# A change to a kernel

A Trainium2 kernel in raw Bass. Each change is traced through the code before it is run; then its result is given, and at the end why.

## The inputs

From the reference program:

~~~python
kernel_name = 'mk_adj_resnorm_d4_adj_64_a9a1d7'
~~~

The reference program's inputs, by name, type and shape:

~~~text
x: float32 [8, 2048, 64]
adj: float32 [2048, 2048]
L0_gnn_embedding: float32 [2048, 16]
L0_gnn_weight: float32 [16, 3, 64, 64]
L0_gnn_bias: float32 [16, 64]
L1_gnn_net_params: float32 [8192]
L2_gnn_weight_self: float32 [64, 64]
L2_gnn_weight_neighbor: float32 [64, 64]
L2_gnn_bias: float32 [64]
L3_gnn_weight: float32 [320, 64]
L3_gnn_bias: float32 [64]
~~~

## The kernel

This version passes the check below. Parts that the changes do not touch are left out, as marked.

~~~python
from contextlib import ExitStack
import concourse.bass as bass
from concourse import mybir
F32 = mybir.dt.float32
F32R = mybir.dt.float32r
BF16 = mybir.dt.bfloat16
I32 = mybir.dt.int32
ALU = mybir.AluOpType
ACT = mybir.ActivationFunctionType
AX = mybir.AxisListType
P = 128
N = 2048
NT = N // P
NC = 4
C = 64
DE = 16
NCH = 4
EPS = 1e-5
NRING = 6
class Queue:
    def __init__(self, name):
        self.name = name
        self.count = 0
        self.waited = {}
        self.ops = []
    def wait(self, *tokens):
        for sem, value in tokens:
            if self.waited.get(sem, 0) < value:
                self.waited[sem] = value
                self.ops.append((None, sem, value))
    def do(self, fn):
        self.ops.append((fn, None, 0))
    def sig(self, fn):
        self.count += 1
        self.ops.append((fn, self.name, 1))
        return (self.name, self.count)
    def onward(self):
        q = Queue(self.name)
        q.count = self.count
        q.waited = dict(self.waited)
        return q
    def replay(self, eng, sems):
        for fn, sem, value in self.ops:
            if fn is None:
                eng.wait_ge(sems[sem], value)
            elif sem is None:
                fn(eng)
            else:
                fn(eng).then_inc(sems[sem], value)
class Loads(Queue):
    def __init__(self, name, counts=None):
        super().__init__(name)
        self.counts = dict(counts or {})
    def dma(self, sem, dst, src):
        self.counts[sem] = self.counts.get(sem, 0) + 16
        self.ops.append((lambda e: e.dma_start(dst, src), sem, 16))
        return (sem, self.counts[sem])
    def onward(self):
        q = Loads(self.name, self.counts)
        q.waited = dict(self.waited)
        return q
class Slot:
    def __init__(self, ap, sem=None):
        self.ap = ap
        self.sem = sem
        self.free = []
class Ring:
    def __init__(self, slots):
        self.slots = list(slots)
        self.taken = []
    def get(self):
        for s in self.taken:
            if s.free is not None:
                self.taken.remove(s)
                self.slots.append(s)
        s = self.slots.pop(0)
        waits, s.free = s.free, None
        self.taken.append(s)
        return s, waits
class Lane:
    def __init__(self, n):
# ... lines 82 to 85 left out
        self.nat_r = [[] for _ in range(NC)]
# ... lines 87 to 92 left out
        self.ready = False
def mm(out, lhsT, rhs, start, stop):
    return lambda e: e.matmul(out, lhsT, rhs, start=start, stop=stop)
def tr(out, src, ident):
    return lambda e: e.transpose(out, src, ident)
def act(out, src, fn, **kw):
    return lambda e: e.activation(out, src, fn, **kw)
def cp(out, src):
    return lambda e: e.copy(out, src)
def tt(out, a, b, op):
    return lambda e: e.tensor_tensor(out, a, b, op)
def ts(out, a, s1, s2, op0, op1=ALU.bypass, **kw):
    return lambda e: e.tensor_scalar(out, a, s1, s2, op0, op1, **kw)
def stt(out, a, s, b, op0, op1):
    return lambda e: e.scalar_tensor_tensor(out, a, s, b, op0, op1)
def red(out, src, op):
    return lambda e: e.tensor_reduce(out, src, axis=AX.X, op=op)
def gnn_stack(nc, xn, xt, a, at, emb, embt, b0, w01, w2, wbd, bias, eye, out, zd, y1d):
    ctx = ExitStack()
    with ctx:
        def sb(name, shape, dt, c=ctx):
            return c.enter_context(nc.sbuf_tensor(name, shape, dt))
        B = sb("B", [P, NT, N], F32R)
        xs = [sb(f"xs{i}", [P, 2, NT, P], F32R) for i in range(2)]
        nat = [sb(f"nat{i}", [P, N], F32) for i in range(2)]
        rrep = sb("rrep", [P, N], F32)
        ring_t = sb("ring", [P, NRING, 512], F32)
        glo = sb("glo", [P, 512], F32R)
        identb = sb("identb", [P, P], BF16)
        identf = sb("identf", [P, P], F32)
        onesf = sb("onesf", [P, P], F32)
        r = sb("r", [P, NT], F32)
        cnt = sb("cnt", [P, 2, NT], F32)
        sml = sb("sml", [P, 2, NC, 4, 8], F32)
        epst = sb("epst", [P, 1], F32)
        bad = sb("bad", [P, 1], F32)
        flag = sb("flag", [1, 1], I32)
        bias_t = sb("bias", [P, 2, C], F32)
        with ExitStack() as scope:
            mb = [sb(f"mb{i}", [P, N], BF16, scope) for i in range(2)]
        with ExitStack() as scope:
            Tw = sb("Tw", [P, 4, DE * C], F32R, scope)
        stg = [sb(f"stg{i}", [P, N], F32) for i in range(2)]
        with ExitStack() as scope:
            embn = sb("embn", [P, NT, DE], F32, scope)
            b0n = sb("b0n", [P, NT, C], F32, scope)
        W = sb("W", [P, 9, P], F32)
        ps = ctx.enter_context(nc.psum_tensor("ps", [P, 8, 512], F32))
        sems = {}
        names = ["pe", "act", "dve", "pool", "c", "w", "b0", "wl", "xin0", "xin1",
                 "z0", "z1", "out0", "out1", "a0", "a1", "a2"] + [f"ring{i}" for i in range(NRING)]
        for n in names:
            sems[n] = ctx.enter_context(nc.semaphore("s_" + n))
        pe, ac, dv, po, sp = Queue("pe"), Queue("act"), Queue("dve"), Queue("pool"), Loads("sp")
        def ch(t, c):
            return t[:, c * 512:(c + 1) * 512]
        def groups(t, c):
            return ch(t, c).rearrange("p (g k) -> p g k", k=C)
        def split(ln, src, written, read, relu=False):
            x = xs[ln.n]
            for c in range(NC):
                hi, lo = (x[:, i, 4 * c:4 * c + 4, :].rearrange("p t k -> p (t k)") for i in range(2))
                s = ch(src, c)
                ac.wait(*written[c], *ln.xs_read)
                t_hi = ac.sig(act(hi, s, ACT.Relu) if relu else cp(hi, s))
                dv.wait(t_hi, *written[c], *ln.xs_read)
                if relu:
                    t_lo = dv.sig(stt(lo, s, 0.0, hi.bitcast(F32), ALU.max, ALU.subtract))
                else:
                    t_lo = dv.sig(tt(lo, s, hi.bitcast(F32), ALU.subtract))
                ln.xs_ready[c] = [t_hi, t_lo]
                read[c] = [t_hi, t_lo]
        def passes(ln, c, bank, general):
            x = xs[ln.n]
            for m in range(NT):
                pe.wait(*ln.xs_ready[m // 4])
                end = m == NT - 1 and not general
                pe.do(mm(bank, x[:, 0, m, :], B[:, m, c * 512:(c + 1) * 512], m == 0, False))
                last = mm(bank, x[:, 1, m, :], B[:, m, c * 512:(c + 1) * 512], False, end)
                if not end:
                    pe.do(last)
            if general:
                for m in range(NT):
                    g, g_free = ring.get()
                    sp.wait(*g_free)
                    t_in = sp.dma(g.sem, g.ap, at[m * P:(m + 1) * P, c * 512:(c + 1) * 512])
                    dv.wait(t_in, *glo_read)
                    t_lo = dv.sig(tt(glo[:], g.ap, B[:, m, c * 512:(c + 1) * 512].bitcast(F32), ALU.subtract))
                    g.free = [t_lo]
                    pe.wait(t_lo)
                    last = mm(bank, x[:, 0, m, :], glo[:], False, m == NT - 1)
                    glo_read[:] = [pe.sig(last)]
                return glo_read[0]
            return pe.sig(last)
        t_x0 = sp.dma("xin0", nat[0][:], xn[0])
        abuf = [rrep, nat[1], nat[0]]
        t_a = [sp.dma("a0", rrep[:], a[0:P, :])]
        sp.dma("c", identf[:], eye)
        sp.dma("c", embn[:], emb)
        t_const = sp.dma("c", bias_t[:], bias)
        t_a.append(sp.dma("a1", nat[1][:], a[P:2 * P, :]))
        w01s = ring_t[:, 0:2, :].rearrange("p a b -> p (a b)")
        w2s = ring_t[:, 2:4, :].rearrange("p a b -> p (a b)")
        sp.dma("w", w01s, w01)
        t_w = sp.dma("w", w2s, w2)
        t_eps = dv.sig(lambda e: e.memset(epst[:], EPS))
        t_ones = dv.sig(lambda e: e.memset(onesf[:], 1.0))
        dv.wait(t_const)
        t_identb = dv.sig(lambda e: e.tensor_copy(identb[:], identf[:]))
        first = Lane(0)
        first.nat_w = [[t_x0]] * NC
        split(first, nat[0], first.nat_w, first.nat_r)
        a_read = [[], [], [tok for toks in first.nat_r for tok in toks]]
        sp.wait(*a_read[2])
        t_a.append(sp.dma("a2", nat[0][:], a[2 * P:3 * P, :]))
        trb = [Slot(ps[:, 2 + i, :].bitcast(BF16).rearrange("p (m n) -> p m n", n=P)) for i in range(2)]
        mb_read = [[], []]
        t_B = []
        for t in range(NT):
            src, m = abuf[t % 3], mb[t % 2]
            dv.wait(t_a[t])
            t_max = dv.sig(red(r[:, t:t + 1], src[:], ALU.max))
            dv.wait(*mb_read[t % 2])
            t_c0 = dv.sig(ts(m[:], src[:], 0.0, 0.0, ALU.is_equal, ALU.add, accum_out=cnt[:, 0, t:t + 1]))
            dv.wait(t_max, t_c0)
            t_m = dv.sig(ts(m[:], src[:], r[:, t:t + 1], 0.0, ALU.is_equal, ALU.add,
                            accum_out=cnt[:, 1, t:t + 1]))
            a_read[t % 3] = [t_m]
            if t + 3 < NT:
                sp.wait(t_m)
                t_a.append(sp.dma(f"a{t % 3}", src[:], a[(t + 3) * P:(t + 4) * P, :]))
            pe.wait(t_m, t_identb)
            for h in range(2):
                pe.wait(*trb[h].free)
                for k in range(8):
                    last = tr(trb[h].ap[:, k, :], m[:, (8 * h + k) * P:(8 * h + k + 1) * P], identb[:])
                    if k < 7:
                        pe.do(last)
                t_tr = pe.sig(last)
                ac.wait(t_tr)
                t_cp = ac.sig(cp(B[:, 8 * h:8 * h + 8, t * P:(t + 1) * P], trb[h].ap))
                trb[h].free = [t_cp]
            mb_read[t % 2] = [t_tr]
            t_B.append(t_cp)
            if t % 4 == 3:
                pe.wait(t_cp)
                t_first = passes(first, t // 4, ps[:, 4 + t // 4, :], False)
        dv.wait(t_m)
        t_1 = dv.sig(tt(cnt[:, 0, :], cnt[:, 0, :], cnt[:, 1, :], ALU.add))
        dv.wait(t_1)
        t_2 = dv.sig(ts(cnt[:, 0, :], cnt[:, 0, :], float(N), None, ALU.not_equal))
        t_3 = dv.sig(ts(cnt[:, 1, :], r[:], 0.0, None, ALU.is_le))
        dv.wait(t_2, t_3)
        t_4 = dv.sig(tt(cnt[:, 0, :], cnt[:, 0, :], cnt[:, 1, :], ALU.max))
        dv.wait(t_4)
        t_bad = dv.sig(red(bad[:], cnt[:, 0, :], ALU.add))
        pe.wait(t_bad, t_ones)
        t_sum = pe.sig(mm(ps[:, 0, 0:1], onesf[:], bad[:], True, True))
        dv.wait(t_sum)
        t_flag = dv.sig(lambda e: e.tensor_copy(flag[:], ps[0:1, 0, 0:1]))
        for q in (pe, ac, dv, po, sp):
            q.wait(t_flag)
        base = (pe, ac, dv, po, sp)
        ways = {}
        for general in (False, True):
            pe, ac, dv, po, sp = (q.onward() for q in base)
            L = [Lane(0), Lane(1)]
            L[0].xs_ready = list(first.xs_ready)
            L[0].xs_read = [t_first]
            for ln in L:
                ln.nat_r = [a_read[1] + a_read[2] for _ in range(NC)]
            glo_read = []
            ring_slots = [Slot(ring_t[:, i, :], f"ring{i}") for i in range(NRING)]
            tmp = Slot(ring_t[:, 0:2, :].rearrange("p a b -> p (a b)").rearrange("p (d o) -> p d o", o=C))
            pair = [Slot(ps[:, 4 + 2 * i:6 + 2 * i, :]) for i in range(2)]
            pbank = Ring([Slot(ps[:, i, :]) for i in range(2)])
            pbank.slots[0].free = [t_flag]
            nbank = Ring([Slot(ps[:, 2 + i, :]) for i in range(2)])
            for i in range(2):
                nbank.slots[i].free = list(trb[i].free)
            ring = Ring(ring_slots[4:6])
            dv.wait(t_w)
            t_1 = dv.sig(tt(w01s[0:C, :], w01s[0:C, :], w2s[0:C, :], ALU.subtract))
            dv.wait(t_1)
            t_2 = dv.sig(ts(w2s, w2s, 2.0, None, ALU.mult))
            ac.wait(t_1, t_2, *mb_read[0], *mb_read[1])
            t_h0 = ac.sig(cp(Tw[:, 0, :], w01s))
            t_h2 = ac.sig(cp(Tw[:, 2, :], w2s))
            dv.wait(t_h0, t_h2, *mb_read[0], *mb_read[1])
            t_l0 = dv.sig(tt(Tw[:, 1, :], w01s, Tw[:, 0, :].bitcast(F32), ALU.subtract))
            t_Tw = dv.sig(tt(Tw[:, 3, :], w2s, Tw[:, 2, :].bitcast(F32), ALU.subtract))
            for i in range(4):
                ring_slots[i].free = [t_l0, t_Tw]
            tmp.free = [t_l0]
            t_Tw = [t_h0, t_h2, t_l0, t_Tw]
            ring = Ring(ring_slots[2:6])
            bt, bt_free = ring.get()
            sp.wait(*bt_free)
            t_b = sp.dma(bt.sem, bt.ap[0:DE, 0:C], b0)
            t_b0n = []
            for c in range(NC):
                g, g_free = ring.get()
                sp.wait(*g_free)
                t_e = sp.dma(g.sem, g.ap[0:DE, :], embt[:, c * 512:(c + 1) * 512])
                nb, nb_free = nbank.get()
                pe.wait(t_e, t_b, *nb_free)
                for k in range(4):
                    last = mm(nb.ap[:, k * C:(k + 1) * C], g.ap[0:DE, k * P:(k + 1) * P], bt.ap[0:DE, 0:C], True, True)
                    if k < 3:
                        pe.do(last)
                t_p = pe.sig(last)
                g.free = [t_p]
                ac.wait(t_p)
                t_p = ac.sig(cp(b0n[:, 4 * c:4 * c + 4, :].rearrange("p t o -> p (t o)"), nb.ap[:, 0:4 * C]))
                nb.free = [t_p]
                t_b0n.append(t_p)
            bt.free = [t_p]
            if general:
                dv.wait(t_flag)
                t_r = dv.sig(lambda e: e.memset(r[:], 1.0))
                for m in range(NT):
                    for c in range(NC):
                        g, g_free = ring.get()
                        sp.wait(*g_free)
                        t_in = sp.dma(g.sem, g.ap, at[m * P:(m + 1) * P, c * 512:(c + 1) * 512])
                        ac.wait(t_in, t_first)
                        t_Bg = ac.sig(cp(B[:, m, c * 512:(c + 1) * 512], g.ap))
                        g.free = [t_Bg]
                pe.wait(t_Bg)
                dv.wait(t_Bg)
                t_spec = [passes(L[0], c, ps[:, 4 + c, :], True) for c in range(NC)]
                L[0].xs_read = [t_spec[-1]]
            else:
                t_r = t_m
                t_spec = [t_first] * NC
            t_rrep = []
            for c in range(NC):
                g, g_free = ring.get()
                dv.wait(t_r, *g_free)
                for k in range(4):
                    t_d = dv.sig(ts(g.ap[:, k * P:(k + 1) * P], identf[:], r[:, 4 * c + k:4 * c + k + 1], None, ALU.mult))
                nb, nb_free = nbank.get()
                pe.wait(t_d, *nb_free)
                t_p = pe.sig(mm(nb.ap, onesf[:], g.ap, True, True))
                g.free = [t_p]
                ac.wait(t_p, *a_read[0])
                t_p = ac.sig(cp(ch(rrep, c), nb.ap))
                nb.free = [t_p]
                t_rrep.append(t_p)
            def scaled(c, bank, t_prod, dst, dst_free):
                dv.wait(t_prod, t_rrep[c], *dst_free)
                t_y = dv.sig(tt(dst, bank.ap, ch(rrep, c), ALU.mult))
                bank.free = [t_y]
                return t_y
            def four(nb, waits, pairs):
                pe.wait(*waits)
                for k in range(4):
                    for i, (src, w) in enumerate(pairs):
                        last = mm(nb.ap[:, k * P:(k + 1) * P], src[:, k * P:(k + 1) * P], w,
                                  i == 0, i == len(pairs) - 1)
                        if k < 3 or i < len(pairs) - 1:
                            pe.do(last)
                return pe.sig(last)
            def turned(nb, waits, src):
                pe.wait(*waits)
                for k in range(4):
                    last = tr(nb.ap[:, k * P:(k + 1) * P], src[:, k * P:(k + 1) * P], identf[:])
                    if k < 3:
                        pe.do(last)
                return pe.sig(last)
            def centre(ln, c):
# ... lines 364 to 366 left out
                t_s = dv.sig(red(s[:, 0, :], v, ALU.add))
                dv.wait(t_s)
                t_s = dv.sig(ts(s[:, 1, :], s[:, 0, :], 1.0 / C, None, ALU.mult))
                dv.wait(t_s)
                t_v = dv.sig(tt(v, v, s[:, 1, :].unsqueeze(2).to_broadcast([P, 8, C]), ALU.subtract))
                q, q_free = ring.get()
                ac.wait(t_v, *q_free)
                t_q = ac.sig(act(q.ap, ch(nat[ln.n], c), ACT.Square))
                ln.nat_w[c] = [t_v]
                ln.norm[c] = (q, t_q)
            def deviate(ln, c):
                q, t_q = ln.norm[c]
                s = sml[:, ln.n, c]
                dv.wait(t_q)
                t_s = dv.sig(red(s[:, 2, :], q.ap.rearrange("p (g k) -> p g k", k=C), ALU.add))
                q.free = [t_s]
                ac.wait(t_s, t_eps)
                ln.norm[c] = ac.sig(act(s[:, 3, :], s[:, 2, :], ACT.Sqrt, scale=1.0 / C, bias=epst[:, 0:1]))
            def normed(ln, c):
                v = groups(nat[ln.n], c)
                s = sml[:, ln.n, c]
                dv.wait(ln.norm[c])
                t_s = dv.sig(lambda e: e.reciprocal(s[:, 0, :], s[:, 3, :]))
                dv.wait(t_s, *ln.nat_w[c])
                ln.nat_w[c] = [dv.sig(tt(v, v, s[:, 0, :].unsqueeze(2).to_broadcast([P, 8, C]), ALU.mult))]
            def after_y1(ln, j, c, y, t_y):
                sp.wait(t_y)
                t_out = sp.dma(y.sem, y1d[j, :, c * 512:(c + 1) * 512], y.ap)
                ln.y1_out = (ln.y1_out + [t_out])[-NC:]
                nb, nb_free = nbank.get()
                t_t = turned(nb, [t_y, *nb_free], y.ap)
                y.free = [t_out, t_t]
                ac.wait(t_t, *ln.nat_r[c])
                t_c = ac.sig(cp(ch(nat[ln.n], c), nb.ap))
                nb.free = [t_c]
                ln.nat_w[c] = [t_c]
            def after_y2(ln, j, c, y, t_y):
                ln.nat_w[c] = [t_y]
            def after_3(ln, j, c, y, t_y):
                nb, nb_free = nbank.get()
                t_p = four(nb, [t_y, t_W, *nb_free], [(y.ap, W[:, 0, :])])
                y.free = [t_p]
                ac.wait(t_p, *ln.stg_r[c])
                t_c = ac.sig(cp(ch(stg[ln.n], c), nb.ap))
                nb.free = [t_c]
                ln.stg_w[c] = [t_c]
            def after_4(ln, j, c, y, t_y):
                nb, nb_free = nbank.get()
                t_p = four(nb, [t_y, t_W, *nb_free], [(y.ap, W[:, 1, :])])
                y.free = [t_p]
                v = ch(nat[ln.n], c)
                dv.wait(t_p, *ln.nat_w[c], *ln.nat_r[c])
                t_v = dv.sig(stt(v, nb.ap, 0.0, v, ALU.max, ALU.add))
                nb.free = [t_v]
                ln.nat_w[c] = [t_v]
            def crossed(ln, c, y, t_y, w_x, w_y, b):
# ... lines 423 to 428 left out
                nb.free = [t_x]
                po.wait(t_t, *ln.nat_w[c], *ln.nat_r[c])
                g = groups(nat[ln.n], c)
                t_b = po.sig(tt(g, g, bias_t[:, b, :].unsqueeze(1).to_broadcast([P, 8, C]), ALU.add))
                nb, nb_free = nbank.get()
                t_p = four(nb, [t_x, t_y, t_W, *nb_free], [(xT.ap, w_x), (y, w_y)])
                xT.free = [t_p]
                dv.wait(t_p, t_b)
                t_v = dv.sig(tt(v, nb.ap, v, ALU.add))
                nb.free = [t_v]
                ln.nat_w[c] = [t_v]
                return t_p
            def after_5(ln, j, c, y, t_y):
                y.free = [crossed(ln, c, y.ap, t_y, W[:, 2, :], W[:, 3, :], 0)]
            def after_6(ln, j, c, y, t_y):
                nb, nb_free = nbank.get()
                t_t = turned(nb, [t_y, *nb_free], y.ap)
                ac.wait(t_t, *ln.stg_r[c])
                t_c = ac.sig(cp(ch(stg[ln.n], c), nb.ap))
                nb.free = [t_c]
                ln.stg_w[c] = [t_c]
                y.free = [t_t, crossed(ln, c, y.ap, t_y, W[:, 4, :], W[:, 5, :], 1)]
            def after_7(ln, j, c, y, t_y):
                nb, nb_free = nbank.get()
                t_p = four(nb, [t_y, t_W, *nb_free], [(y.ap, W[:, 6, :])])
                y.free = [t_p]
                v = ch(nat[ln.n], c)
                dv.wait(t_p, *ln.nat_w[c], *ln.nat_r[c])
                t_v = dv.sig(tt(v, nb.ap, v, ALU.add))
                nb.free = [t_v]
                ln.nat_w[c] = [t_v]
            def phase(ln, j, after, norm, given=None):
                for c in range(NC):
                    if given is None:
                        bank, bank_free = pbank.get()
                        pe.wait(*bank_free)
                        t_prod = passes(ln, c, bank.ap, general)
                        ln.xs_read = [t_prod]
                    else:
                        bank, t_prod = given[c]
                    if c > 0:
                        after(ln, j, *late)
                        if norm:
                            if c > 1:
                                deviate(ln, c - 2)
                            centre(ln, c - 1)
                            if c > 1:
                                normed(ln, c - 2)
                    if after is after_y2:
                        y, y_free = Slot(ch(nat[ln.n], c)), ln.nat_r[c]
                    else:
                        y, y_free = ring.get()
                    late = (c, y, scaled(c, bank, t_prod, y.ap, y_free))
                    if given is None:
                        yield
                after(ln, j, *late)
                if norm:
                    deviate(ln, 2)
                    centre(ln, 3)
                    normed(ln, 2)
                    deviate(ln, 3)
                    normed(ln, 3)
                yield
            def per_node(ln, j):
# ... lines 493 to 497 left out
                def prepare(c, q):
                    lo_p, hi_p = slice(C * q, C * q + C), slice(C - C * q, 2 * C - C * q)
                    if q == 0:
                        for i in range(2):
                            S = st[:, 4 + 2 * (c % 2) + i, :]
                            a_, b_ = slice(C * i, C * i + C), slice(C - C * i, 2 * C - C * i)
                            ac.wait(*ln.nat_w[c], *s_read[c % 2])
                            t_h = ac.sig(cp(S[a_, :], ch(nat[n], c)[a_, :]))
                            dv.wait(t_h, *ln.nat_w[c], *s_read[c % 2])
                            t_l = dv.sig(tt(S[b_, :], ch(nat[n], c)[a_, :], S[a_, :].bitcast(F32), ALU.subtract))
                            ready[c, i] = [t_h, t_l]
                        ln.nat_r[c] = ready[c, 0] + ready[c, 1]
                    g, g_free = ring.get()
                    sp.wait(*g_free, *ln.y1_out)
                    sp.dma(g.sem, g.ap[0:C, :], xt[2 * j + q, :, c * 512:(c + 1) * 512])
                    t_in = sp.dma(g.sem, g.ap[C:P, :], y1d[j, C * q:C * q + C, c * 512:(c + 1) * 512])
                    H, Lo = st[:, 2 * q, :], st[:, 2 * q + 1, :]
                    ac.wait(t_in, *hl_read[q])
                    t_h = ac.sig(cp(H, g.ap))
                    dv.wait(t_h, *hl_read[q])
                    t_l = dv.sig(tt(Lo, g.ap, H.bitcast(F32), ALU.subtract))
                    g.free = [t_h, t_l]
                    ready[c, q] += [t_h, t_l]
                prepare(0, 0)
                yield
                for u in range(2 * NC):
                    c, q = u // 2, u % 2
                    if u + 1 < 2 * NC:
                        prepare((u + 1) // 2, (u + 1) % 2)
                    H, Lo, S = st[:, 2 * q, :], st[:, 2 * q + 1, :], st[:, 4 + 2 * (c % 2) + q, :]
                    pe.wait(*ready[c, q], *t_Tw)
                    for k in range(4):
                        pr = pair[k % 2]
                        pe.wait(*pr.free)
                        cols = slice(k * P, (k + 1) * P)
                        for h in range(2):
                            w = slice(512 * h, 512 * h + 512)
                            seq = [(H, 0), (H, 1), (Lo, 0), (S, 2), (S, 3)]
                            for i, (src, wi) in enumerate(seq):
                                last = mm(pr.ap[:, h, :], src[:, cols], Tw[:, wi, w], i == 0, i == 4)
                                if h == 0 or i < 4:
                                    pe.do(last)
                        t_T = pe.sig(last)
                        t = 4 * c + k
                        dv.wait(t_T, *tmp.free)
                        T = pr.ap.rearrange("p h (d o) -> p (h d) o", o=C)
                        t_s = dv.sig(tt(tmp.ap, T, embn[:, t, :].unsqueeze(2).to_broadcast([P, DE, C]), ALU.mult))
                        pr.free = [t_s]
                        dv.wait(t_s, *ln.nat_r[c])
                        t_a_ = dv.sig(red(nat[n][:, t * P + q * C:t * P + q * C + C],
                                          tmp.ap.rearrange("p d o -> p o d"), ALU.add))
                        tmp.free = [t_a_]
                    hl_read[q] = [t_T]
                    ln.xs_read = [t_T]
                    if q == 1:
                        s_read[c % 2] = [t_T]
                        g, g_free = ring.get()
                        sp.wait(*g_free)
                        t_in = sp.dma(g.sem, g.ap, xn[j, :, c * 512:(c + 1) * 512])
                        po.wait(t_in, t_a_)
                        t_v = po.sig(tt(ch(nat[n], c), ch(nat[n], c), g.ap, ALU.add))
                        g.free = [t_v]
                        v = ch(nat[n], c).rearrange("p (t q o) -> p t q o", q=2, o=C)
                        po.wait(t_v, t_b0n[c])
                        t_v = po.sig(tt(v, v, b0n[:, 4 * c:4 * c + 4, :].unsqueeze(2).to_broadcast([P, 4, 2, C]), ALU.add))
                        ln.nat_w[c] = [t_v]
                    elif c > 0:
                        if c > 1:
                            deviate(ln, c - 2)
                        centre(ln, c - 1)
                        if c > 1:
                            normed(ln, c - 2)
                    yield
                deviate(ln, 2)
                centre(ln, 3)
# ... lines 573 to 575 left out
                yield
            def chunk(ln, src, sem):
                for toks in ln.nat_r + ln.nat_w:
                    sp.wait(*toks)
                t_in = sp.dma(sem, nat[ln.n][:], src)
                ln.nat_w = [[t_in]] * NC
                ln.nat_w = [list(w) for w in ln.nat_w]
                split(ln, nat[ln.n], ln.nat_w, ln.nat_r)
            def lane(ln):
                n = ln.n
                for j in (n, n + 2):
                    given = None
                    if j == 0:
                        given = [(Slot(ps[:, 4 + c, :]), t_spec[c]) for c in range(NC)]
                    else:
                        chunk(ln, xn[j], f"xin{n}")
                        yield
                    yield from phase(ln, j, after_y1, False, given)
                    if given:
                        for i in range(2):
                            pair[i].free = given[2 * i][0].free + given[2 * i + 1][0].free
                    split(ln, nat[n], ln.nat_w, ln.nat_r)
                    yield
                    yield from phase(ln, j, after_y2, False)
                    yield from per_node(ln, j)
                    if j < 2:
                        for c in range(NC):
                            sp.wait(*ln.nat_w[c])
                            t_z = sp.dma(f"z{j}", zd[j, :, c * 512:(c + 1) * 512], ch(nat[n], c))
                        ln.nat_r = [[t_z] for _ in range(NC)]
                        ln.spilled = [t_z]
                ln.ready = True
                while not all(x.ready for x in L) or t_W is None:
                    yield
                for j in (n + 2, n):
                    if j < 2:
                        sp.wait(*ln.spilled)
                        chunk(ln, zd[j], f"z{j}")
                    else:
                        split(ln, nat[n], ln.nat_w, ln.nat_r)
                    yield
                    yield from phase(ln, j, after_3, False)
                    split(ln, stg[n], ln.stg_w, ln.stg_r, relu=True)
                    yield
                    yield from phase(ln, j, after_4, True)
                    split(ln, nat[n], ln.nat_w, ln.nat_r)
                    yield
# ... lines 623 to 636 left out
            while gens:
# ... lines 638 to 642 left out
                if t_W is None and all(ln.ready for ln in L):
                    t_l0 = [pair[0].free[0], pair[1].free[0], *L[0].xs_read, *L[1].xs_read] + [
                        tok for ln in L for toks in ln.nat_w for tok in toks]
                    sp.wait(*t_l0)
                    t_in = sp.dma("wl", W[:], wbd)
                    dv.wait(t_in)
                    dv.sig(tt(W[:, 6, :], W[:, 6, :], W[:, 8, :], ALU.add))
                    t_1 = dv.sig(tt(W[:, 5, :], W[:, 5, :], W[:, 7, :], ALU.add))
                    dv.wait(t_1)
                    t_1 = dv.sig(tt(W[:, 4, :], W[:, 4, :], W[:, 6, :], ALU.subtract))
                    dv.wait(t_1)
                    t_W = dv.sig(ts(W[:, 6, :], W[:, 6, :], 2.0, None, ALU.mult))
                    for ln in L:
                        ln.stg_r = [list(t_l0) for _ in range(NC)]
                    for s in ring_slots[0:2]:
                        s.free = list(tmp.free)
                    ring.slots += ring_slots[0:2]
                    for i, banks in enumerate((pbank, nbank)):
                        for k in range(2):
                            s = Slot(ps[:, 4 + 2 * i + k, :])
                            s.free = list(pair[i].free)
                            banks.slots.append(s)
            for ln in L:
                sp.wait(*ln.done)
            ways[general] = (pe, ac, dv, po, sp)
        with nc.Block() as block:
            def emit(eng, i):
                base[i].replay(eng, sems)
                v = eng.value_load(flag[0:1, 0:1], min_val=0, max_val=N)
                with eng.If(v == 0):
                    ways[False][i].replay(eng, sems)
                with eng.Else():
                    ways[True][i].replay(eng, sems)
            @block.tensor
            def _(eng):
                emit(eng, 0)
            @block.scalar
            def _(eng):
                emit(eng, 1)
            @block.vector
            def _(eng):
                emit(eng, 2)
            @block.gpsimd
            def _(eng):
                emit(eng, 3)
            @block.sync
            def _(eng):
                emit(eng, 4)
def kernel(**inputs):
# ... lines 692 to 695 left out
    x, adj = f["x"], f["adj"]
    def diag(w):
        z = np.zeros((P, P), w.dtype)
        z[:C, :C] = w
        z[C:, C:] = w
        return z
# ... lines 702 to 721 left out
    args = [nc.dram_tensor("in_" + k, v.shape, F32, kind="ExternalInput").ap() for k, v in arrays.items()]
    args.append(nc.dram_tensor("out", (NCH, P, N), F32, kind="ExternalOutput").ap())
    args.append(nc.dram_tensor("zd", (2, P, N), F32).ap())
    args.append(nc.dram_tensor("y1d", (NCH, P, N), F32).ap())
# ... lines 726 to 729 left out
~~~

## The check

Each version is built for the chip and then run in the instruction-level simulator with its race detector on. The run must end, and the outputs must be finite and agree with the reference within bounds. A version can fail by a data race, a semaphore race, a deadlock, NaN or inf, wrong values, a read of memory that it has not written, or a refusal by the build. The simulator fills memory that was never written with NaN and refuses most reads of bytes that still belong to an earlier tile.

## Change 1, to the kernel above

~~~diff
--- before.py
+++ after.py
@@ -103,8 +103,8 @@
     return lambda e: e.tensor_tensor(out, a, b, op)
 def ts(out, a, s1, s2, op0, op1=ALU.bypass, **kw):
     return lambda e: e.tensor_scalar(out, a, s1, s2, op0, op1, **kw)
-def stt(out, a, s, b, op0, op1):
-    return lambda e: e.scalar_tensor_tensor(out, a, s, b, op0, op1)
+def stt(out, a, s, b, op0, op1, **kw):
+    return lambda e: e.scalar_tensor_tensor(out, a, s, b, op0, op1, **kw)
 def red(out, src, op):
     return lambda e: e.tensor_reduce(out, src, axis=AX.X, op=op)
 def gnn_stack(nc, xn, xt, a, at, emb, embt, b0, w01, w2, wbd, bias, eye, out, zd, y1d):
@@ -122,7 +122,8 @@
         identf = sb("identf", [P, P], F32)
         onesf = sb("onesf", [P, P], F32)
         r = sb("r", [P, NT], F32)
-        cnt = sb("cnt", [P, 2, NT], F32)
+        cnt = sb("cnt", [P, NT], F32)
+        neg = sb("neg", [P, NT], F32)
         sml = sb("sml", [P, 2, NC, 4, 8], F32)
         epst = sb("epst", [P, 1], F32)
         bad = sb("bad", [P, 1], F32)
@@ -130,17 +131,19 @@
         bias_t = sb("bias", [P, 2, C], F32)
         with ExitStack() as scope:
             mb = [sb(f"mb{i}", [P, N], BF16, scope) for i in range(2)]
+            astg = sb("astg", [P, N], F32, scope)
         with ExitStack() as scope:
             Tw = sb("Tw", [P, 4, DE * C], F32R, scope)
         stg = [sb(f"stg{i}", [P, N], F32) for i in range(2)]
         with ExitStack() as scope:
             embn = sb("embn", [P, NT, DE], F32, scope)
-            b0n = sb("b0n", [P, NT, C], F32, scope)
+            b0t = sb("b0t", [DE, C], F32, scope)
+            ring_x = sb("ring_x", [P, 2, 512], F32, scope)
         W = sb("W", [P, 9, P], F32)
         ps = ctx.enter_context(nc.psum_tensor("ps", [P, 8, 512], F32))
         sems = {}
         names = ["pe", "act", "dve", "pool", "c", "w", "b0", "wl", "xin0", "xin1",
-                 "z0", "z1", "out0", "out1", "a0", "a1", "a2"] + [f"ring{i}" for i in range(NRING)]
+                 "z0", "z1", "out0", "out1", "a0", "a1", "a2"] + [f"ring{i}" for i in range(NRING + 2)]
         for n in names:
             sems[n] = ctx.enter_context(nc.semaphore("s_" + n))
         pe, ac, dv, po, sp = Queue("pe"), Queue("act"), Queue("dve"), Queue("pool"), Loads("sp")
@@ -185,43 +188,45 @@
                 return glo_read[0]
             return pe.sig(last)
         t_x0 = sp.dma("xin0", nat[0][:], xn[0])
-        abuf = [rrep, nat[1], nat[0]]
-        t_a = [sp.dma("a0", rrep[:], a[0:P, :])]
+        abuf = [nat[1], astg, nat[0]]
+        t_a = [sp.dma("a0", abuf[0][:], a[0:P, :]), sp.dma("a1", abuf[1][:], a[P:2 * P, :])]
         sp.dma("c", identf[:], eye)
         sp.dma("c", embn[:], emb)
+        sp.dma("c", b0t[:], b0)
         t_const = sp.dma("c", bias_t[:], bias)
-        t_a.append(sp.dma("a1", nat[1][:], a[P:2 * P, :]))
-        w01s = ring_t[:, 0:2, :].rearrange("p a b -> p (a b)")
-        w2s = ring_t[:, 2:4, :].rearrange("p a b -> p (a b)")
-        sp.dma("w", w01s, w01)
-        t_w = sp.dma("w", w2s, w2)
-        t_eps = dv.sig(lambda e: e.memset(epst[:], EPS))
-        t_ones = dv.sig(lambda e: e.memset(onesf[:], 1.0))
-        dv.wait(t_const)
-        t_identb = dv.sig(lambda e: e.tensor_copy(identb[:], identf[:]))
+        t_ones = po.sig(lambda e: e.memset(onesf[:], 1.0))
+        t_eps = po.sig(lambda e: e.memset(epst[:], EPS))
+        po.wait(t_const)
+        t_identb = po.sig(lambda e: e.tensor_copy(identb[:], identf[:]))
         first = Lane(0)
         first.nat_w = [[t_x0]] * NC
         split(first, nat[0], first.nat_w, first.nat_r)
         a_read = [[], [], [tok for toks in first.nat_r for tok in toks]]
         sp.wait(*a_read[2])
         t_a.append(sp.dma("a2", nat[0][:], a[2 * P:3 * P, :]))
+        w01s = ring_t[:, 0:2, :].rearrange("p a b -> p (a b)")
+        w2s = ring_t[:, 2:4, :].rearrange("p a b -> p (a b)")
+        sp.dma("w", w01s, w01)
+        t_w = sp.dma("w", w2s, w2)
         trb = [Slot(ps[:, 2 + i, :].bitcast(BF16).rearrange("p (m n) -> p m n", n=P)) for i in range(2)]
         mb_read = [[], []]
-        t_B = []
+        diag = Slot(ring_t[:, 4, :])
+        rbank = [Slot(ps[:, i, :]) for i in range(2)]
+        t_rrep = []
         for t in range(NT):
             src, m = abuf[t % 3], mb[t % 2]
+            ac.wait(t_a[t], *mb_read[t % 2])
+            t_S = ac.sig(act(m[:], src[:], ACT.Sign))
             dv.wait(t_a[t])
             t_max = dv.sig(red(r[:, t:t + 1], src[:], ALU.max))
-            dv.wait(*mb_read[t % 2])
-            t_c0 = dv.sig(ts(m[:], src[:], 0.0, 0.0, ALU.is_equal, ALU.add, accum_out=cnt[:, 0, t:t + 1]))
-            dv.wait(t_max, t_c0)
-            t_m = dv.sig(ts(m[:], src[:], r[:, t:t + 1], 0.0, ALU.is_equal, ALU.add,
-                            accum_out=cnt[:, 1, t:t + 1]))
-            a_read[t % 3] = [t_m]
+            dv.wait(t_max, t_S)
+            t_c = dv.sig(stt(src[:], src[:], r[:, t:t + 1], m[:], ALU.is_equal, ALU.not_equal,
+                             accum_out=cnt[:, t:t + 1]))
+            a_read[t % 3] = [t_c]
             if t + 3 < NT:
-                sp.wait(t_m)
+                sp.wait(t_c)
                 t_a.append(sp.dma(f"a{t % 3}", src[:], a[(t + 3) * P:(t + 4) * P, :]))
-            pe.wait(t_m, t_identb)
+            pe.wait(t_S, t_identb)
             for h in range(2):
                 pe.wait(*trb[h].free)
                 for k in range(8):
@@ -232,24 +237,33 @@
                 ac.wait(t_tr)
                 t_cp = ac.sig(cp(B[:, 8 * h:8 * h + 8, t * P:(t + 1) * P], trb[h].ap))
                 trb[h].free = [t_cp]
-            mb_read[t % 2] = [t_tr]
-            t_B.append(t_cp)
+            mb_read[t % 2] = [t_tr, t_c]
             if t % 4 == 3:
+                c = t // 4
                 pe.wait(t_cp)
-                t_first = passes(first, t // 4, ps[:, 4 + t // 4, :], False)
-        dv.wait(t_m)
-        t_1 = dv.sig(tt(cnt[:, 0, :], cnt[:, 0, :], cnt[:, 1, :], ALU.add))
-        dv.wait(t_1)
-        t_2 = dv.sig(ts(cnt[:, 0, :], cnt[:, 0, :], float(N), None, ALU.not_equal))
-        t_3 = dv.sig(ts(cnt[:, 1, :], r[:], 0.0, None, ALU.is_le))
-        dv.wait(t_2, t_3)
-        t_4 = dv.sig(tt(cnt[:, 0, :], cnt[:, 0, :], cnt[:, 1, :], ALU.max))
+                t_first = passes(first, c, ps[:, 4 + c, :], False)
+                po.wait(t_max, t_const, *diag.free)
+                for k in range(4):
+                    t_d = po.sig(ts(diag.ap[:, k * P:(k + 1) * P], identf[:], r[:, 4 * c + k:4 * c + k + 1], None, ALU.mult))
+                pe.wait(t_d, t_ones, *rbank[c % 2].free)
+                t_p = pe.sig(mm(rbank[c % 2].ap, onesf[:], diag.ap, True, True))
+                diag.free = [t_p]
+                ac.wait(t_p)
+                t_p = ac.sig(cp(ch(rrep, c), rbank[c % 2].ap))
+                rbank[c % 2].free = [t_p]
+                t_rrep.append(t_p)
+        dv.wait(t_c)
+        t_2 = dv.sig(ts(neg[:], r[:], 0.0, None, ALU.is_le))
+        dv.wait(t_2)
+        t_4 = dv.sig(tt(cnt[:], cnt[:], neg[:], ALU.add))
         dv.wait(t_4)
-        t_bad = dv.sig(red(bad[:], cnt[:, 0, :], ALU.add))
-        pe.wait(t_bad, t_ones)
+        t_bad = dv.sig(red(bad[:], cnt[:], ALU.add))
+        pe.wait(t_bad, t_ones, *rbank[0].free)
         t_sum = pe.sig(mm(ps[:, 0, 0:1], onesf[:], bad[:], True, True))
         dv.wait(t_sum)
-        t_flag = dv.sig(lambda e: e.tensor_copy(flag[:], ps[0:1, 0, 0:1]))
+        t_some = dv.sig(ts(bad[0:1, :], ps[0:1, 0, 0:1], 0.5, None, ALU.is_ge))
+        dv.wait(t_some)
+        t_flag = dv.sig(lambda e: e.tensor_copy(flag[:], bad[0:1, :]))
         for q in (pe, ac, dv, po, sp):
             q.wait(t_flag)
         base = (pe, ac, dv, po, sp)
@@ -262,54 +276,24 @@
             for ln in L:
                 ln.nat_r = [a_read[1] + a_read[2] for _ in range(NC)]
             glo_read = []
-            ring_slots = [Slot(ring_t[:, i, :], f"ring{i}") for i in range(NRING)]
-            tmp = Slot(ring_t[:, 0:2, :].rearrange("p a b -> p (a b)").rearrange("p (d o) -> p d o", o=C))
+            slots = [Slot(ring_t[:, i, :], f"ring{i}") for i in range(NRING)]
+            slots += [Slot(ring_x[:, i, :], f"ring{NRING + i}") for i in range(2)]
+            tmp = [Slot(ring_t[:, 2 * i:2 * i + 2, :].rearrange("p a b -> p (a b)").rearrange(
+                "p (d o) -> p d o", o=C)) for i in range(2)]
+            slots[4].free = list(diag.free)
             pair = [Slot(ps[:, 4 + 2 * i:6 + 2 * i, :]) for i in range(2)]
             pbank = Ring([Slot(ps[:, i, :]) for i in range(2)])
             pbank.slots[0].free = [t_flag]
+            pbank.slots[1].free = list(rbank[1].free)
             nbank = Ring([Slot(ps[:, 2 + i, :]) for i in range(2)])
             for i in range(2):
                 nbank.slots[i].free = list(trb[i].free)
-            ring = Ring(ring_slots[4:6])
-            dv.wait(t_w)
-            t_1 = dv.sig(tt(w01s[0:C, :], w01s[0:C, :], w2s[0:C, :], ALU.subtract))
-            dv.wait(t_1)
-            t_2 = dv.sig(ts(w2s, w2s, 2.0, None, ALU.mult))
-            ac.wait(t_1, t_2, *mb_read[0], *mb_read[1])
-            t_h0 = ac.sig(cp(Tw[:, 0, :], w01s))
-            t_h2 = ac.sig(cp(Tw[:, 2, :], w2s))
-            dv.wait(t_h0, t_h2, *mb_read[0], *mb_read[1])
-            t_l0 = dv.sig(tt(Tw[:, 1, :], w01s, Tw[:, 0, :].bitcast(F32), ALU.subtract))
-            t_Tw = dv.sig(tt(Tw[:, 3, :], w2s, Tw[:, 2, :].bitcast(F32), ALU.subtract))
-            for i in range(4):
-                ring_slots[i].free = [t_l0, t_Tw]
-            tmp.free = [t_l0]
-            t_Tw = [t_h0, t_h2, t_l0, t_Tw]
-            ring = Ring(ring_slots[2:6])
-            bt, bt_free = ring.get()
-            sp.wait(*bt_free)
-            t_b = sp.dma(bt.sem, bt.ap[0:DE, 0:C], b0)
-            t_b0n = []
-            for c in range(NC):
-                g, g_free = ring.get()
-                sp.wait(*g_free)
-                t_e = sp.dma(g.sem, g.ap[0:DE, :], embt[:, c * 512:(c + 1) * 512])
-                nb, nb_free = nbank.get()
-                pe.wait(t_e, t_b, *nb_free)
-                for k in range(4):
-                    last = mm(nb.ap[:, k * C:(k + 1) * C], g.ap[0:DE, k * P:(k + 1) * P], bt.ap[0:DE, 0:C], True, True)
-                    if k < 3:
-                        pe.do(last)
-                t_p = pe.sig(last)
-                g.free = [t_p]
-                ac.wait(t_p)
-                t_p = ac.sig(cp(b0n[:, 4 * c:4 * c + 4, :].rearrange("p t o -> p (t o)"), nb.ap[:, 0:4 * C]))
-                nb.free = [t_p]
-                t_b0n.append(t_p)
-            bt.free = [t_p]
+            ring = Ring(slots[4:])
+            t_spec = [t_first] * NC
             if general:
-                dv.wait(t_flag)
-                t_r = dv.sig(lambda e: e.memset(r[:], 1.0))
+                dv.wait(t_rrep[-1])
+                t_r = dv.sig(lambda e: e.memset(rrep[:], 1.0))
+                t_scale = [t_r] * NC
                 for m in range(NT):
                     for c in range(NC):
                         g, g_free = ring.get()
@@ -323,24 +307,24 @@
                 t_spec = [passes(L[0], c, ps[:, 4 + c, :], True) for c in range(NC)]
                 L[0].xs_read = [t_spec[-1]]
             else:
-                t_r = t_m
-                t_spec = [t_first] * NC
-            t_rrep = []
-            for c in range(NC):
-                g, g_free = ring.get()
-                dv.wait(t_r, *g_free)
-                for k in range(4):
-                    t_d = dv.sig(ts(g.ap[:, k * P:(k + 1) * P], identf[:], r[:, 4 * c + k:4 * c + k + 1], None, ALU.mult))
-                nb, nb_free = nbank.get()
-                pe.wait(t_d, *nb_free)
-                t_p = pe.sig(mm(nb.ap, onesf[:], g.ap, True, True))
-                g.free = [t_p]
-                ac.wait(t_p, *a_read[0])
-                t_p = ac.sig(cp(ch(rrep, c), nb.ap))
-                nb.free = [t_p]
-                t_rrep.append(t_p)
+                t_scale = t_rrep
+            def layer0_weights():
+                room = mb_read[0] + mb_read[1] + a_read[1]
+                dv.wait(t_w)
+                t_1 = dv.sig(tt(w01s[0:C, :], w01s[0:C, :], w2s[0:C, :], ALU.subtract))
+                dv.wait(t_1)
+                t_2 = dv.sig(ts(w2s, w2s, 2.0, None, ALU.mult))
+                ac.wait(t_1, t_2, *room)
+                t_h0 = ac.sig(cp(Tw[:, 0, :], w01s))
+                t_h2 = ac.sig(cp(Tw[:, 2, :], w2s))
+                dv.wait(t_h0, t_h2, *room)
+                t_l0 = dv.sig(tt(Tw[:, 1, :], w01s, Tw[:, 0, :].bitcast(F32), ALU.subtract))
+                t_l2 = dv.sig(tt(Tw[:, 3, :], w2s, Tw[:, 2, :].bitcast(F32), ALU.subtract))
+                tmp[0].free, tmp[1].free = [t_l0], [t_l2]
+                t_Tw[:] = [t_h0, t_h2, t_l0, t_l2]
+            t_Tw = []
             def scaled(c, bank, t_prod, dst, dst_free):
-                dv.wait(t_prod, t_rrep[c], *dst_free)
+                dv.wait(t_prod, t_scale[c], *dst_free)
                 t_y = dv.sig(tt(dst, bank.ap, ch(rrep, c), ALU.mult))
                 bank.free = [t_y]
                 return t_y
@@ -518,6 +502,12 @@
                     t_l = dv.sig(tt(Lo, g.ap, H.bitcast(F32), ALU.subtract))
                     g.free = [t_h, t_l]
                     ready[c, q] += [t_h, t_l]
+                def gather(at_, tm, t_s):
+                    dv.wait(t_s, *ln.nat_r[at_ // 512])
+                    t_g = dv.sig(red(nat[n][:, at_:at_ + C], tm.ap[:, 0:8, :].rearrange("p d o -> p o d"), ALU.add))
+                    tm.free = [t_g]
+                    return t_g
+                pending = None
                 prepare(0, 0)
                 yield
                 for u in range(2 * NC):
@@ -539,14 +529,18 @@
                                     pe.do(last)
                         t_T = pe.sig(last)
                         t = 4 * c + k
-                        dv.wait(t_T, *tmp.free)
+                        tm = tmp[k % 2]
+                        dv.wait(t_T, *tm.free)
                         T = pr.ap.rearrange("p h (d o) -> p (h d) o", o=C)
-                        t_s = dv.sig(tt(tmp.ap, T, embn[:, t, :].unsqueeze(2).to_broadcast([P, DE, C]), ALU.mult))
+                        t_s = dv.sig(tt(tm.ap, T, embn[:, t, :].unsqueeze(2).to_broadcast([P, DE, C]), ALU.mult))
                         pr.free = [t_s]
-                        dv.wait(t_s, *ln.nat_r[c])
-                        t_a_ = dv.sig(red(nat[n][:, t * P + q * C:t * P + q * C + C],
-                                          tmp.ap.rearrange("p d o -> p o d"), ALU.add))
-                        tmp.free = [t_a_]
+                        po.wait(t_s)
+                        t_s = po.sig(tt(tm.ap[:, 0:8, :], tm.ap[:, 0:8, :], tm.ap[:, 8:16, :], ALU.add))
+                        if pending:
+                            t_acc = gather(*pending)
+                        pending = (t * P + q * C, tm, t_s)
+                    t_acc = gather(*pending)
+                    pending = None
                     hl_read[q] = [t_T]
                     ln.xs_read = [t_T]
                     if q == 1:
@@ -554,12 +548,25 @@
                         g, g_free = ring.get()
                         sp.wait(*g_free)
                         t_in = sp.dma(g.sem, g.ap, xn[j, :, c * 512:(c + 1) * 512])
-                        po.wait(t_in, t_a_)
+                        po.wait(t_in, t_acc)
                         t_v = po.sig(tt(ch(nat[n], c), ch(nat[n], c), g.ap, ALU.add))
                         g.free = [t_v]
+                        g, g_free = ring.get()
+                        sp.wait(*g_free)
+                        t_in = sp.dma(g.sem, g.ap[0:DE, :], embt[:, c * 512:(c + 1) * 512])
+                        nb, nb_free = nbank.get()
+                        pe.wait(t_in, t_const, *nb_free)
+                        for k in range(4):
+                            last = mm(nb.ap[:, k * C:(k + 1) * C], g.ap[0:DE, k * P:(k + 1) * P], b0t[:], True, True)
+                            if k < 3:
+                                pe.do(last)
+                        t_b = pe.sig(last)
+                        g.free = [t_b]
                         v = ch(nat[n], c).rearrange("p (t q o) -> p t q o", q=2, o=C)
-                        po.wait(t_v, t_b0n[c])
-                        t_v = po.sig(tt(v, v, b0n[:, 4 * c:4 * c + 4, :].unsqueeze(2).to_broadcast([P, 4, 2, C]), ALU.add))
+                        b0n = nb.ap[:, 0:4 * C].rearrange("p (t o) -> p t o", o=C)
+                        dv.wait(t_v, t_b)
+                        t_v = dv.sig(tt(v, v, b0n.unsqueeze(2).to_broadcast([P, 4, 2, C]), ALU.add))
+                        nb.free = [t_v]
                         ln.nat_w[c] = [t_v]
                     elif c > 0:
                         if c > 1:
@@ -595,6 +602,8 @@
                         for i in range(2):
                             pair[i].free = given[2 * i][0].free + given[2 * i + 1][0].free
                     split(ln, nat[n], ln.nat_w, ln.nat_r)
+                    if given:
+                        layer0_weights()
                     yield
                     yield from phase(ln, j, after_y2, False)
                     yield from per_node(ln, j)
@@ -605,7 +614,9 @@
                         ln.nat_r = [[t_z] for _ in range(NC)]
                         ln.spilled = [t_z]
                 ln.ready = True
-                while not all(x.ready for x in L) or t_W is None:
+                while t_W is None:
+                    yield
+                for _ in range(3 * n):
                     yield
                 for j in (n + 2, n):
                     if j < 2:
@@ -654,9 +665,12 @@
                     t_W = dv.sig(ts(W[:, 6, :], W[:, 6, :], 2.0, None, ALU.mult))
                     for ln in L:
                         ln.stg_r = [list(t_l0) for _ in range(NC)]
-                    for s in ring_slots[0:2]:
-                        s.free = list(tmp.free)
-                    ring.slots += ring_slots[0:2]
+                    for s in ring.slots + ring.taken:
+                        assert s.free is not None
+                    ring = Ring(slots[0:NRING])
+                    for i in range(4):
+                        slots[i].free = list(tmp[i // 2].free)
+                    sp.wait(*slots[6].free, *slots[7].free)
                     for i, banks in enumerate((pbank, nbank)):
                         for k in range(2):
                             s = Slot(ps[:, 4 + 2 * i + k, :])
~~~

### Trace

1. The hunks, in diff order.
- `stt` forwards `**kw`.
- `cnt` shrinks to [P, NT] and `neg` is new.
- `astg` joins the `mb` scope. `b0t` and `ring_x` replace `b0n`. Two more ring semaphores are named.
- The prologue moves `onesf`, `epst` and `identb` to the pool queue. `abuf` becomes `[nat[1], astg, nat[0]]`.
- The mask becomes `ACT.Sign`, and one in-place `stt` with `accum_out` does the check.
- `rrep` is built in the base loop through `diag` (ring_t slot 4) and banks 0 and 1.
- The flag goes through `bad`.
- In each way, ring slots 4..7 form the ring, `tmp` becomes a pair, and `layer0_weights` is called later.
- `per_node` splits the reduction over pool and vector and computes b0n per chunk in an nbank bank.
- The lane offset and the ring rebuild at the W load change.

2. Space in bytes per partition.
- B 131072, xs 32768, nat 16384, rrep 8192, ring 12288 and glo 2048 give 202752.
- identb, identf and onesf add 1280; r, cnt and neg 192; sml 1024; bias 512; the three small tiles at most 96. That gives 205856.
- The scopes close one after another, so mb+astg (8192+8192), Tw (16384) and stg (16384) share 16384, giving 222240.
- embn 1024 + b0t 256 + ring_x 4096 = 5376, against W's 4608, gives 227616.
- 224 KiB is 229376. The old kernel used 256 bytes less, already above the 208 KiB that remain with DMA scratch, so that carveout is evidently not charged in full here. It fits.

3. Does the new mask give the same B? With nonnegative entries and one positive value per row, Sign gives 1 where a equals r and 0 elsewhere, as the old equality did. A negative entry gives -1, and `(a==r)` is 0 or 1, so `not_equal` yields 1. An all-zero row gives 1 against 0, and `is_le` flags it too. Any count sends the run to the general way, which reloads B from `at`. The Trainium skill does not say how a scalar_tensor_tensor accumulator combines elements. A sum of zeros stays 0 on the fast way, and a spurious count would only select the general way.

4. Base loop hazards. At t=0, `ac.wait(t_a[0])` precedes Sign into mb0; DVE reduces the max, then waits `t_max, t_S` and overwrites src in place. The reload for t+3 waits `t_c`, which follows both readers. At t=2, ac waits `mb_read[0] = [t_tr, t_c]` from t=0, covering PE's and DVE's reads of mb0. At t=15 src is `abuf[0]`, nat[1]. nat[0] first holds xn[0], and its `a2` load waits for split's reads. Each a-semaphore has one load in flight.

5. Does `ln.nat_r = a_read[1] + a_read[2]` miss nat[1]'s last reader, now `a_read[0]` from t=15? It does omit it, but every queue ends base with `q.wait(t_flag)`, a later value on the vector semaphore than that `t_c`. A load into nat[1] therefore cannot start early.

6. Removed wait: `dv.wait(t_const)`, though DVE later reads `embn`. Pool waits t_const (now 4 × 16 = 64) before `t_identb`; PE waits t_identb; DVE waits `t_sum` from PE. The chain orders the loads before `embn` is read. bias_t readers on pool are covered directly, and `pe.wait(t_in, t_const, ...)` covers b0t.

7. rrep. At c=0 pool waits `t_max` of t=3 and writes four 128-column pieces. t_d is the fourth pool count, so PE sees all four. PE writes bank 0, ac copies. c=1 uses bank 1; c=2 waits bank 0's copy; c=3 bank 1's. diag waits for the previous matmul. The sum matmul waits `rbank[0].free`, and pbank slot 1 inherits rbank[1]'s. Banks 2-3 and 4-7 are disjoint from these. In the general way the memset of rrep waits `t_rrep[-1]`, the last ac copy.

8. Flag. DVE writes `bad[0:1, :]` after `t_sum`, so PE has finished reading bad. The copy to int32 waits t_some. The value is 0 or 1, within max_val.

9. Tw overlays mb and astg. `room` holds both mb_read lists and `a_read[1]`, astg's last reader. Can a lane reach `*t_Tw` while the list is empty? Lane 0's `given` phase yields only at its end, then `layer0_weights()` runs before the following yield. Lane 1 must pass its chunk, two phases with a yield per chunk and a split first. The scheduler lines are partly left out, as are parts of per_node and centre; the printed ones show no route that gets there sooner.

10. tmp pair, per unit. k=0 multiplies into tmp0, pool folds 8:16 onto 0:8, pending is tmp0. k=1 uses tmp1, then gathers tmp0. k=2 waits tmp0.free from that gather, then gathers tmp1. k=3 gathers tmp0, and after the loop tmp1 is gathered. Each gather waits the pool fold. Destination t·128 + q·64 divided by 512 gives c, so the right nat_r is used. Initially tmp0 waits t_l0 and tmp1 t_l2, and ac's copies precede both.

11. b0n. Four K=16 matmuls write 64 columns each of an nbank bank after `nb_free`; nothing accumulates, so each start flag is harmless. DVE waits t_b and the pool add, reading one PSUM and one SBUF tensor; pool never touches PSUM. The pattern keeps the three free dims the same op had on pool. `nb.free` and `nat_w[c]` take the DVE token.

12. W load. W's 4608 bytes cover embn, b0t and 3328 bytes of ring_x, yet `sp.wait(*slots[6].free, *slots[7].free)` is printed after the DMA. Can the load overtake a ring_x reader? The DMA waits t_l0, with every nat_w of both lanes. xn slots feed the pool add and then DVE's add; embt slots feed t_b and that same add; Square slots feed the deviation, Sqrt and normed; prepare slots feed H and Lo, thus t_T in xs_read. y1 stores were waited by sp in prepare. y slots otherwise feed scaled results that lead into per_node. All readers precede t_l0.

13. Ring supply. Before W four slots remain, as before, and the added embt slot is taken after xn's is freed. Every wait names a token already emitted, so no cycle arises, and the later `3 * n` yields change only interleaving. The rebuilt ring gives slots 0-3 tmp's tokens.

14. Nothing printed leaves an access unordered. The riskiest is W loading over ring_x, closed by `sp.wait(*t_l0)` before that DMA. Remaining doubt lies in the `stt` accumulator and the hidden lines. The forecast is a pass.

Verdict before the run: it passes the check (chance of passing: 83 in 100).

### Result

The version passed the check.

## Why change 1 passed

A near version failed with a data race:

~~~text
RaceCondition: Single-core race (core 0)
WRITE(ring) without proper synchronization with prior op READ(ring) which is Pool instruction #55, but this WRITE is only synchronized with Pool instructions through #54.
Prior Instruction I-27594 :  PL TensorTensor wait:S[s_dve]>=158 out=[dt.float32@ring_set+1024:[[3072, 128], [1, 512]]] in=[dt.float32@ring_set+1024:[[3072, 128], [1, 512]], dt.float32@ring_set+1536:[[3072, 128], [1, 512]]] op=AluOpType.add  update:S[s_pool]++1
[cut]
~~~

From that version to this one:

~~~diff
--- before.py
+++ after.py
@@ -540,7 +540,6 @@
                             t_acc = gather(*pending)
                         pending = (t * P + q * C, tm, t_s)
-                    if q == 1:
-                        t_acc = gather(*pending)
-                        pending = None
+                    t_acc = gather(*pending)
+                    pending = None
                     hl_read[q] = [t_T]
                     ln.xs_read = [t_T]
~~~

The place most easily broken is the pair `tmp`, which both lanes share. A gather is held back one step in `pending`, and `gather` is what sets `tm.free`. In the passing version `t_acc = gather(*pending)` runs after every k loop, before that unit's `yield`. When the other lane may resume, both `tmp[0].free` and `tmp[1].free` therefore name the latest gathers, and each gather waits for its Pool fold through `t_s`.

The near version did this only under `if q == 1:`. After a q = 0 unit, the fold of k = 3 on `tmp[1]` was emitted but `tmp[1].free` still named the gather of k = 1. In the same lane, the next unit's k = 0 gathers it before k = 1 reuses `tmp[1]`. Across the `yield`, the other lane can reach `tmp[1]` first.

The message fits: the prior op is the Pool add reading `ring_set+1024` and `+1536`, which are ring slots 2 and 3, `tmp[1]`. The write was synchronized through Pool #54, not #55. The writer is unnamed, likely the other lane's DVE multiply into `tm.ap`.

The deciding rule comes from the code, and the message fits it: before another lane can take a slot, its free list must name its last user or a later token that covers it, unless the queue has already waited for one.

On a chip. No chip run of this version is shown, and a pass in the simulator leaves that open.

The trace in hindsight. Step 10 decided it, with "after the loop tmp1 is gathered", which is the line that the near version lacks for q = 0. It traced one lane inside one unit and did not ask what the other lane finds in `tmp[1].free` across the `yield`, so its reason is incomplete there. Step 14 put the greatest risk in W over ring_x, which `sp.wait(*t_l0)` does close. 

Step 9 leaned on scheduler lines that are partly left out, and said so. The result settles, for the simulator, the `stt` accumulator doubt of step 3 so far as the test's inputs use it, and the hidden lines. The result does not state which way was taken.

To carry over. When a change delays the instruction that sets a shared slot's free token, check that it is emitted before every yield at which another lane can take that slot, not only before the same lane's next use.
